# A change to a kernel

A Trainium2 kernel in raw Bass. Each change is traced through the code before it is run; then its result is given, and at the end why.

## The inputs

From the reference program:

~~~python
kernel_name = 'mk_cond_resid_d2_seqx_r2_c85c95'
~~~

The reference program's inputs, by name, type and shape:

~~~text
x: float32 [8, 512, 512]
cond_1024: float32 [8, 512]
L0_cond_base_layer: float32 [512, 512]
L0_cond_w1: float32 [512, 512]
L0_cond_b1: float32 [512]
L0_cond_w2: float32 [512, 8192]
L0_cond_b2: float32 [8192]
L0_cond_ln_g: float32 [512]
L0_cond_ln_b: float32 [512]
L1_cond_router_W: float32 [1024, 8]
L1_cond_router_bias: float32 [8]
L1_cond_w1: float32 [512, 1024]
L1_cond_w3: float32 [512, 1024]
L1_cond_w2: float32 [1024, 512]
L1_cond_W1e: float32 [8, 512, 512]
L1_cond_W2e: float32 [8, 512, 512]
~~~

## The kernel

This version passes the check below. Parts that the changes do not touch are left out, as marked.

~~~python
from contextlib import ExitStack
import concourse.bass as bass
from concourse import mybir
ALU = mybir.AluOpType
ACT = mybir.ActivationFunctionType
F32 = mybir.dt.float32
F32R = mybir.dt.float32r
I32 = mybir.dt.int32
U32 = mybir.dt.uint32
AX = mybir.AxisListType.X
ds = bass.ds
P = 128
TOPK = 2
LN_EPS = 1e-5
GATE_EPS = 1e-9
CH = 512
ROW, EROW, LAST = range(3)
COLS = 3
def build(nc, x, cond, base, cw1, cb1, cw2, cb2, ln_g, ln_b, rw, rb, w1, w3, w2, w1e, w2e, out):
    NB, T, D = x.shape
    KC = D // P
    TT = T // P
    HS = w1.shape[1]
    HC = HS // P
    E, _, HE = w1e.shape
    RK = cw2.shape[1] // (2 * D)
    N = NB * T
    NT = N // P
    GR = TT * P
# ... lines 30 to 32 left out
    PIECES = (2 * KC * HS + HC * D) // PIECE
    GROUPS_MAX = (N * TOPK + E * (GR - 1)) // GR
    SURE = N * TOPK // GR
    TAB = -(-(GROUPS_MAX + 1) // 8) * 8
    assert NB == 8 and T == D == HE == CH and TT == KC == 4 and E == 8 and HS == 1024 and RK == 8
    EARLY = 2
# ... lines 39 to 41 left out
    LOW, SCORES, STACK = 32, 64, 96
    KS = 72
    GB = 2
    GT = GB * TT
# ... lines 46 to 54 stand in the diff
    ys_d = nc.dram_tensor("ys_d", (GROUPS_MAX * GR, D), F32, kind="Internal").ap()
    x_view = x.rearrange("b (t p) d -> p (b t) d", p=P)
    x1_view = x1_d.rearrange("(n p) d -> p n d", p=P)
    out_view = out.rearrange("b (t p) d -> p (b t) d", p=P)
# ... lines 59 to 64 left out
    def row_bc(v, parts):
        return v.rearrange("(a n) -> a n", a=1).broadcast_to([parts, v.shape[0]])
    with ExitStack() as ctx:
        def sb(name, shape, dt=F32, where=ctx):
            return where.enter_context(nc.sbuf_tensor(name, shape, dt))
        def sem(name):
            return ctx.enter_context(nc.semaphore(name))
        M = [ctx.enter_context(nc.psum_tensor(f"M{i}", [P, CH], F32)) for i in range(4)]
        K = [ctx.enter_context(nc.psum_tensor(f"K{i}", [P, CH], F32)) for i in range(2)]
        L = ctx.enter_context(nc.psum_tensor("L", [P, CH], F32))
        Rb = ctx.enter_context(nc.psum_tensor("Rb", [P, CH], F32))
        U = K
        V = [L, Rb]
        G = K + V
# ... lines 79 to 82 left out
        WP, TP, SP_, XWP = M[2], M[3], L, Rb
        with ExitStack() as st:
            w2c = sb("w2c", [P, RING, KC, CC], F32, st)
            with ExitStack() as z:
# ... lines 87 to 94 left out
            XTB = sb("XTB", [P, KC, RK, 2, NB], F32, st)
        with ExitStack() as st:
# ... lines 97 to 99 left out
        with ExitStack() as st:
            sb("piece_hold", [P, KC * QC], F32, st)
            stkb = sb("stkb", [KS, D], F32R, st)
        with ExitStack() as st:
# ... lines 104 to 109 stand in the diff
            bh = sb("bh", [P, KC, D], F32R, st)
            bl = sb("bl", [P, KC, D], F32R, st)
            xtok = sb("xtok", [P, TT, D], F32, st)
            x1tok5 = sb("x1tok5", [P, TT, D], F32, st)
        w2h = sb("w2h", [P, HC, D], F32R)
        w2l = sb("w2l", [P, HC, D], F32R)
# ... lines 116 to 123 left out
        pos_all = sb("pos_all", [P, NT * TOPK])
        pos_int = sb("pos_int", [P, NT * TOPK], I32)
        ypos = sb("ypos", [P, NT * TOPK], I32)
        gate_all = sb("gate_all", [P, NT * TOPK])
        pos_fix = sb("pos_fix", [P, TT * TOPK], I32)
# ... lines 129 to 136 left out
        with ExitStack() as st:
# ... lines 138 to 143 left out
            msk = sb("msk", [P, GT, TOPK, E], F32, st)
            tk = sb("tk", [P, GT, TOPK, E], F32, st)
            sg = sb("sg", [P, GT * TOPK], F32, st)
            mkE = sb("mkE", [P, E, GT + 2], F32, st)
            pre = sb("pre", [P, E, GT + 2], F32, st)
            keep = sb("keep", [P, E, GT + 2], F32, st)
            at = sb("at", [P, E, GT + 1], F32, st)
        tw = sb("tw", [P, 12, E])
        twi = sb("twi", [P, 4, E], I32)
# ... lines 153 to 159 stand in the diff
        x1h = sb("x1h", [P, KC, T], F32R)
        x1l = sb("x1l", [P, KC, T], F32R)
        with ExitStack() as st:
            with ExitStack() as z:
                XW = sb("XW", [P, D], F32, z)
# ... lines 165 to 167 left out
            with ExitStack() as z:
# ... lines 169 to 172 left out
        with ExitStack() as st:
            hg = sb("hg", [P, 2, T], F32, st)
            yo = sb("yo", [P, TT, D], F32, st)
        slf = sb("slf", [P, 2, T])
        gTh = sb("gTh", [P, 2, T], F32R)
        gTl = sb("gTl", [P, 2, T], F32R)
# ... lines 179 to 207 left out
        with ExitStack() as st:
# ... lines 209 to 216 left out
            hTl = sb("hTl", [P, KC, GR], F32R, st)
            e2raw = sb("e2raw", [P, KC, D], F32, st)
        with ExitStack() as st:
            xres = sb("xres", [P, TT, D], F32, st)
# ... lines 221 to 228 stand in the diff
        w2c_in = [sem(f"w2c_in{i}") for i in range(RING)]
        wraw_in = [sem(f"wraw_in{i}") for i in range(2)]
        base_in = [sem(f"base_in{k}") for k in range(KC)]
        consts = sem("consts")
        waited = {e.engine: sem(f"waited_{n}") for n, e in
                  (("sp", nc.sync), ("pool", nc.gpsimd), ("dve", nc.vector), ("act", nc.scalar), ("pe", nc.tensor))}
# ... lines 235 to 250 left out
        xw_out = sem("xw_out")
# ... lines 252 to 258 left out
        sb_in = [sem(f"sb_in{i}") for i in range(2)]
# ... lines 260 to 294 left out
        pad_out = sem("pad_out")
        tabs = sem("tabs")
        dt_ = sem("dt")
        dy = sem("dy")
# ... lines 299 to 306 stand in the diff
                self.g_lo = sem(f"g_lo_{tag}")
# ... lines 308 to 313 stand in the diff
        xr_in = sem("xr_in")
        xt_f = sem("xt_f")
        xg_hi = sem("xg_hi")
        xg_lo = sem("xg_lo")
# ... lines 318 to 322 left out
        e2_lo = sem("e2_lo")
# ... lines 324 to 328 left out
        y_sb = sem("y_sb")
        y_out = [sem(f"y_out{i}") for i in range(2)]
        xq_in = sem("xq_in")
        xq_turned = sem("xq_turned")
        xres_in = sem("xres_in")
        xf_hi = sem("xf_hi")
        xf_lo = sem("xf_lo")
        pos_f = sem("pos_f")
        y_in = sem("y_in")
        gate_f = sem("gate_f")
        acc = sem("acc")
        comb = sem("comb")
# ... lines 341 to 357 left out
        K_USES = [("x", 0, 0), ("x", 0, 1), ("x", 0, 3)] + [("x", b, t) for b in range(1, NB) for t in range(TT)]
# ... lines 359 to 363 left out
        def k_free(eng, kind, b, t):
            n = K_AT[kind, b, t] - 2
            if n >= 0:
                was, wb, wt = K_USES[n]
# ... lines 368 to 379 left out
        def value(eng, col, at_, hi, lo=0):
            alone(eng)
            return eng.value_load(tab_i[0:1, ds(at_ * COLS + col, 1)], min_val=lo, max_val=hi)
        H_FREE, Y_FREE, YO_FREE = 2, KC, 16
        def groups(eng, body):
            last = value(eng, LAST, 0, GROUPS_MAX - 1, 1)
# ... lines 386 to 389 left out
        def alone(eng):
            eng.sem_inc(waited[eng.engine], 1)
        def acc_before(m):
            return m * (2 * TT) if isinstance(m, int) and m <= 1 else m * (2 * TT) - TT
        def first(b):
            return isinstance(b, int) and b == 0
# ... lines 396 to 408 left out
        def ffn_act(act, ffn, b, none, after={}, amid={}):
            for h in range(HC):
                n = b * HC + h
                act.wait_ge(ffn.u_ps, n + 1)
                if h >= 2 or not none:
                    act.wait_ge(ffn.g_lo, n - 1)
                nc.scalar.activation(slf[:, h % 2], U[h % 2][:], ACT.Silu).then_inc(ffn.silu, 1)
                if h in amid:
                    amid[h]()
                act.wait_ge(ffn.g_f, n + 1)
                before(act, ffn, b, h, none)
                nc.scalar.copy(gTh[:, h % 2], slf[:, h % 2]).then_inc(ffn.g_hi, 1)
                if h in after:
                    after[h]()
        def ffn_dve(dve, ffn, b, after={}, amid={}):
            for h in range(HC):
                n = b * HC + h
                dve.wait_ge(ffn.silu, n + 1)
                dve.wait_ge(ffn.v_ps, n + 1)
                nc.vector.tensor_tensor(slf[:, h % 2], V[h % 2][:], slf[:, h % 2], ALU.mult).then_inc(ffn.g_f, 1)
                if h in amid:
                    amid[h]()
                dve.wait_ge(ffn.g_hi, n + 1)
                nc.vector.tensor_tensor(gTl[:, h % 2], slf[:, h % 2], gTh[:, h % 2].bitcast(F32),
                                        ALU.subtract).then_inc(ffn.g_lo, 1)
                if h in after:
                    after[h]()
        def load_piece(sp, n):
# ... lines 437 to 439 left out
            if n % 3 < 2:
                src = (w1, w3)[n % 3].rearrange("(k p) c -> p k c", p=P)[:, :, n // 3 * QC:(n // 3 + 1) * QC]
# ... lines 442 to 446 left out
        def ranks(g):
            if g == NG - 1:
                return M[TT - 1][:, 0:(GT + 1) * E]
            at_ = 2 * GT * E + (g % 2) * (GT + 1) * E
            return Rb[:, at_:at_ + (GT + 1) * E]
# ... lines 452 to 457 stand in the diff
                sp.dma_start(dst, src).then_inc(small_in, 16)
            for t in range(TT):
                sp.dma_start(xtok[:, t], x_view[:, t, :]).then_inc(x_in[t], 16)
# ... lines 461 to 469 left out
            def load_x(b, t):
                home, landed, _ = x_home(b)
# ... lines 472 to 558 left out
            def load_rows(g):
                row = value(sp, ROW, g, E * REGION - GR)
                rows = xs_d[ds(row, GR), :].rearrange("(n t) (j f) -> j t n f", t=32, j=4)
# ... lines 562 to 587 left out
            last = value(sp, LAST, 0, GROUPS_MAX - 1, SURE - 1)
# ... lines 589 to 605 left out
            def load_quarters(b):
                alone(sp)
                rows = quarters(b + F0)
                for j in range(4):
                    sp.dma_start(xq[32 * j:32 * j + 32].rearrange("p t i f -> p (t i) f"), rows[j]).then_inc(xq_in, 16)
            load_quarters(0)
            store_y(last, 0)
            store_y(last, 1)
            sp.wait_ge(acc, TT)
            sp.wait_ge(x1_out[HELD], 32)
            sp.dma_start(xres[:], x1_view[:, HELD * TT:(HELD + 1) * TT, :]).then_inc(xres_in, 16)
            sp.wait_ge(xq_turned, TT)
            load_quarters(1)
            sp.wait_ge(comb, TT)
            sp.dma_start(out_view[:, KEPT * TT:(KEPT + 1) * TT, :], total[:]).then_inc(out_st, 16)
            sp.wait_ge(acc, acc_before(1) + TT)
            sp.dma_start(xres[:], x1_view[:, F0 * TT:(F0 + 1) * TT, :]).then_inc(xres_in, 16)
            sp.wait_ge(comb, 2 * TT)
            sp.dma_start(out_view[:, HELD * TT:(HELD + 1) * TT, :], total[:]).then_inc(out_st, 16)
            def fblock(b, ends):
                sp.wait_ge(acc, acc_before(b + 1) + TT)
# ... lines 627 to 633 stand in the diff
                sp.dma_start(out_view[:, ds(b * TT + (F0 - 1) * TT, TT), :], total[:]).then_inc(out_st, 16)
                for t in range(TT if ends else 0):
                    sp.wait_ge(comb, (b + 2) * TT + t + 1)
                    sp.dma_start(out_view[:, (b + F0) * TT + t:(b + F0) * TT + t + 1, :], total[:, t:t + 1]).then_inc(out_st, 16)
            with sp.Fori(1, NF - 1) as b:
                fblock(b, False)
            fblock(NF - 1, True)
            sp.wait_ge(out_st, 16 * (NB - 1 + TT))
        @block.gpsimd
        def _(pool):
            nc.gpsimd.memset(ident[:], 0.0).then_inc(consts, 1)
            nc.gpsimd.memset(ones[:], 1.0).then_inc(consts, 1)
            pool.wait_ge(consts, 2)
            nc.gpsimd.affine_select(out=ident[:], in_=ident[:], compare_op=ALU.not_equal, fill=1.0, base=0,
                                    pattern=[[-1, P]], channel_multiplier=1).then_inc(consts, 1)
            pool.wait_ge(base_lo, KC)
            nc.gpsimd.affine_select(out=upper[:], in_=ones[:], compare_op=ALU.is_gt, fill=0.0, base=0,
                                    pattern=[[1, P]], channel_multiplier=-1).then_inc(consts, 1)
            nc.gpsimd.iota(iota8[:], pattern=[[1, E]], base=0, channel_multiplier=0,
                           allow_small_or_imprecise_dtypes=True).then_inc(consts, 1)
# ... lines 654 to 673 left out
            def load_factors(home, blocks, landed):
                alone(pool)
                for rows, src in (((0, RK), xwh_rows), ((RK, 2 * RK), xwh_rows), ((2 * RK, 3 * RK), xwl_rows),
                                  ((LOW, LOW + RK), xwh_rows)):
                    pool.dma_start(home[rows[0]:rows[1]], src[1][:, blocks]).then_inc(landed, 16)
            pool.wait_ge(xw_hi, 1)
            alone(pool)
            pool.dma_start(xwh_d, XWh[:]).then_inc(xw_out, 16)
            pool.wait_ge(xw_lo, 1)
            alone(pool)
            pool.dma_start(xwl_d, XWl[:]).then_inc(xw_out, 16)
            pool.wait_ge(consts, 17)
            pool.wait_ge(xw_out, 32)
            load_factors(SB, slice(0, EARLY), sb_in[0])
            load_factors(SBx, slice(EARLY, NB), sb_in[1])
            for b in range(NB):
                pool.wait_ge(pos_rdy, b // GB + 1)
                x1_ready(pool, b)
                alone(pool)
                for t in range(TT):
                    for k in range(TOPK):
                        c = (b * TT + t) * TOPK + k
# ... lines 696 to 701 stand in the diff
            pool.wait_ge(ys_zero, 16 * (GROUPS_MAX - SURE))
            for s in range(2):
                pool.wait_ge(y_out[s], last * 16 + (16 + YO_FREE))
            pool.wait_ge(y_ps, last * TT + (TT + Y_FREE))
            alone(pool)
            def gather(b, m):
                nc.gpsimd.tensor_copy(pos_fix[:], ypos[:, ds(b * (TT * TOPK), TT * TOPK)]).then_inc(pos_f, 1)
                pool.wait_ge(pos_f, m + 1)
                if not (isinstance(m, int) and m == 0):
                    pool.wait_ge(comb, m * TT)
                alone(pool)
                for c in range(TT * TOPK):
# ... lines 714 to 716 left out
                    ).then_inc(y_in, 16)
                pool.wait_ge(y_in, (m + 1) * (16 * TT * TOPK))
            gather(KEPT, 0)
# ... lines 720 to 723 left out
        def _(act):
# ... lines 725 to 821 left out
            def cut_e1(g, m):
# ... lines 823 to 826 left out
                nc.scalar.copy(e1h[:, :, cols], e1raw[:, :, cols]).then_inc(e1_hi, 1)
            def cut_e2(g, m):
                act.wait_ge(e2_in, g * 16 + 16)
                act.wait_ge(y_ps, g * TT + Y_FREE)
                nc.scalar.copy(e2h[:, m], e2raw[:, m]).then_inc(e2_hi, 1)
            def cut_x(g, t):
                act.wait_ge(xt_f, g * TT + t + 1)
                if first(g):
                    act.wait_ge(S.v_ps, 2 * HC)
                else:
                    act.wait_ge(h_ps, g * KC)
                nc.scalar.copy(x1h[:, :, t * P:(t + 1) * P], xt[:, t % 2]).then_inc(xg_hi, 1)
            def gelu(g, m):
                act.wait_ge(h_ps, g * KC + m + 1)
                act.wait_ge(ht_lo, g * KC + (m - 1 + H_FREE))
                nc.scalar.activation(hg[:, m % 2], G[m][:], ACT.Gelu).then_inc(h_g, 1)
                act.wait_ge(h_g, g * KC + m + 1)
                act.wait_ge(y_ps, g * TT + Y_FREE)
                nc.scalar.copy(hTh[:, m], hg[:, m % 2]).then_inc(ht_hi, 1)
            def keep_y(g, t):
# ... lines 847 to 855 stand in the diff
            first_rows = {HC - 1: lambda: (cut_x(0, 0), cut_x(0, 1))}
            first_e1 = {2: lambda: (cut_e1(0, 0), cut_e1(0, 1)), 3: lambda: (cut_e1(0, 2), cut_e1(0, 3))}
            ffn_act(act, S, 1, False, first_e1, first_rows)
            act.sem_inc(y_sb, Y_FREE)
            cut_x(0, 2)
            cut_x(0, 3)
            act.wait_ge(S.g_lo, 2 * HC)
            nc.scalar.activation(gelu_on[:], iotap[:], ACT.Gelu).then_inc(a0, 1)
            def pass_group(g, n):
# ... lines 865 to 876 left out
                gelu(g, 3)
                if n is not None:
                    cut_e1(n, 3)
# ... lines 880 to 903 stand in the diff
                n[0] += 1
                ins.then_inc(dt_, 1)
                dve.wait_ge(dt_, n[0])
            tt, ts, red = nc.vector.tensor_tensor, nc.vector.tensor_scalar, nc.vector.tensor_reduce
            cnt, nt, ends, past, rows, t9 = (tw[:, i] for i in (0, 1, 2, 3, 4, 9))
            col = [tab[:, i:i + 1] for i in range(COLS)]
            tmp = [tw[:, 10, i:i + 1] for i in range(2)]
            link(nc.vector.scalar_tensor_tensor(out=cnt, in0=iota8[:], scalar=-float(REGION), in1=taken[:],
                                                op0=ALU.mult, op1=ALU.add))
            link(ts(twi[:, 0], cnt, float(GR - 1), None, ALU.add))
            link(ts(twi[:, 0], twi[:, 0], 9, None, ALU.logical_shift_right))
            link(nc.vector.tensor_copy(nt, twi[:, 0]))
            link(nc.vector.tensor_tensor_scan(ends, ones[:, 0:E], nt, 0.0, ALU.mult, ALU.add))
            link(ts(past, ends, iotap[:, 0:1], None, ALU.is_le))
            link(red(tmp[1], past, AX, ALU.add))
            link(ts(col[EROW], tmp[1], float(E - 1), float(KC), ALU.min, ALU.mult))
            link(ts(rows, nt, -float(GR), float(REGION), ALU.mult, ALU.add))
            link(tt(rows, rows, past, ALU.mult))
# ... lines 922 to 928 left out
        def rows_in_ys(dve):
            n = [0]
            def link(ins):
                n[0] += 1
                ins.then_inc(dy, 1)
                dve.wait_ge(dy, n[0])
            tt, ts = nc.vector.tensor_tensor, nc.vector.tensor_scalar
# ... lines 936 to 942 left out
        def gate_weights(dve):
            n = [0]
            def link(ins):
                n[0] += 1
                ins.then_inc(gates, 1)
                dve.wait_ge(gates, n[0])
            tt, ts = nc.vector.tensor_tensor, nc.vector.tensor_scalar
# ... lines 950 to 962 left out
        def _(dve):
            tt, ts = nc.vector.tensor_tensor, nc.vector.tensor_scalar
            n0 = [0]
            def link(ins):
                n0[0] += 1
                ins.then_inc(d0, 1)
                dve.wait_ge(d0, n0[0])
# ... lines 970 to 984 left out
            def st_lo(b):
                dve.wait_ge(s_hi, b + 1)
                rows = slice(LOW, LOW + RK)
# ... lines 988 to 1228 left out
            for t in range(TT):
                dve.wait_ge(S.sum_ps, t + 1)
                for j in range(4):
                    own = x1tok[i][:, t].rearrange("p (j c f) -> p j c f", j=4, c=KC)[:, j]
                    ins = nc.vector.scalar_tensor_tensor(
# ... lines 1234 to 1269 left out
            last = groups(dve, pass_group)
            def prepare(b, m):
                nc.vector.tensor_copy(gate_fix[:], gate_all[:, ds(b * (TT * TOPK), TT * TOPK)]).then_inc(gate_f, 1)
                dve.wait_ge(gate_f, m + 1)
                dve.wait_ge(xres_in, m * 16 + 16)
                if not first(m):
                    dve.wait_ge(out_st, m * 16)
            def fused(t, part, scale, n, done_):
                if n is not None:
                    dve.wait_ge(acc, n)
                    ins = nc.vector.scalar_tensor_tensor(out=total[:, t], in0=part, scalar=scale, in1=total[:, t],
                                                         op0=ALU.mult, op1=ALU.add)
                else:
                    for j in range(4):
                        ins = nc.vector.scalar_tensor_tensor(
# ... lines 1285 to 1287 left out
                            op0=ALU.mult, op1=ALU.add)
                ins.then_inc(done_, 1)
            def add_shared(t, of, n, done_):
                if isinstance(of, int) and of == 0:
                    dve.wait_ge(S.sum_ps, TT + t + 1)
                else:
                    dve.wait_ge(F.sum_ps, of * TT - 2 * TT + (t + 1))
                fused(t, M[t][:], 1.0 / 3, n, done_)
# ... lines 1296 to 1339 stand in the diff
        def _(pe):
            mm = nc.tensor.matmul
            def mm3(o, ah, al, bh_, bl_, start, stop):
                mm(o, ah, bh_, start=start, stop=False)
                mm(o, ah, bl_, start=False, stop=False)
                return mm(o, al, bh_, start=False, stop=stop)
            def turn8(dst, at_, src, k):
                return nc.tensor.transpose(dst[:, at_ + k * 8:at_ + (k + 1) * 8], src[:, k * P:(k + 1) * P], ident[0:8, 0:8])
            def xtr_part(b, t, c):
# ... lines 1349 to 1353 left out
                bank = k_bank("x", b, t)
                last_mm = nc.tensor.transpose(bank[:, c * P:(c + 1) * P], home[:, t, c * P:(c + 1) * P], ident[:])
                if c == KC - 1:
                    last_mm.then_inc(xt_ps, 1)
# ... lines 1358 to 1360 left out
            def base_half(b, t, half, between=lambda n: None):
# ... lines 1362 to 1374 left out
                rows = slice(t * P, (t + 1) * P)
                for i in range(2):
# ... lines 1377 to 1381 left out
                    last_mm = mm(bank[:], xh[:, c, rows], bl[:, c], start=False, stop=(c == KC - 1 and b < EARLY))
# ... lines 1383 to 1385 left out
            def pair(t, c, between=lambda n: None):
                xh, xl = xT[0]
                rows = slice(t * P, (t + 1) * P)
# ... lines 1389 to 1396 left out
                last_mm = mm(M[t][:], xh[:, c, rows], bl[:, c], start=False, stop=(c == KC - 1))
# ... lines 1398 to 1412 left out
            def scores(b):
# ... lines 1414 to 1420 left out
                for k in range(KC):
                    mm(s_bank(b)[0:STACK, :], SA[:, k, b], xh[:, k], start=(k == 0), stop=False)
                    last_mm = mm(s_bank(b)[0:STACK, :], SA[:, k, b], xl[:, k], start=False, stop=(k == KC - 1))
# ... lines 1424 to 1571 left out
            def ffn(S, b, xh, xl, banks, x_ready, sum_free, w13_ready=lambda h, i: None, w2_ready=lambda h: None, ups_first=False,
                    before_sums=lambda: None):
                def sums(h):
                    pe.wait_ge(S.g_lo, b * HC + h + 1)
                    w2_ready(h)
                    for t in range(TT):
                        if h == 0:
                            sum_free(t)
                        rows = slice(t * P, (t + 1) * P)
                        s_ = h % 2
                        last_mm = mm3(M[t][:], gTh[:, s_, rows], gTl[:, s_, rows], w2h[:, h], w2l[:, h], h == 0, h == HC - 1)
                        if h == HC - 1:
                            last_mm.then_inc(S.sum_ps, 1)
                    if h < HC - 1:
                        last_mm.then_inc(S.o_ps, 1)
                for h in range(HC):
                    n = b * HC + h
                    if h >= 2 or banks is None:
                        pe.wait_ge(S.silu, n - 1)
                        pe.wait_ge(S.g_f, n - 1)
                    part, cols = h * P // QC, slice(h * P % QC, h * P % QC + P)
                    for i, (bank, s_) in enumerate(((U[h % 2], S.u_ps), (V[h % 2], S.v_ps))):
                        w13_ready(h, i)
                        if h < 2 and banks is not None:
                            banks(h, i)
                        for k in range(KC):
                            if h == 0 and i == 0:
                                x_ready(k)
                            last_mm = mm3(bank[:], w13h[:, i, part, k, cols], w13l[:, i, part, k, cols], xh[:, k], xl[:, k],
                                          k == 0, k == KC - 1)
                        last_mm.then_inc(s_, 1)
                    if ups_first and h == HC - 2:
                        continue
                    if ups_first and h == HC - 1:
                        sums(HC - 3)
                    if h == 1:
                        before_sums()
                    if h > 0:
                        sums(h - 1)
                sums(HC - 1)
# ... lines 1612 to 1627 left out
            def mm1(g):
                pe.wait_ge(xg_lo, g * TT + TT)
                for m in range(KC):
# ... lines 1631 to 1633 left out
                    for k in range(KC):
                        last_mm = mm3(G[m][:], e1h[:, k, cols], e1l[:, k, cols], x1h[:, k], x1l[:, k], k == 0, k == KC - 1)
                    last_mm.then_inc(h_ps, 1)
            def mm2(g):
                for m in range(KC):
                    pe.wait_ge(ht_lo, g * KC + (m + 1 + H_FREE))
                    pe.wait_ge(e2_lo, g * KC + m + 1)
                    for t in range(TT):
                        if m == 0:
                            pe.wait_ge(h_g, g * KC + t + 1)
                        rows = slice(t * P, (t + 1) * P)
                        last_mm = mm3(G[t][:], hTh[:, m, rows], hTl[:, m, rows], e2h[:, m], e2l[:, m], m == 0, m == KC - 1)
                        if m == KC - 1:
                            last_mm.then_inc(y_ps, 1)
            pe.sem_inc(y_ps, Y_FREE)
            pe.wait_ge(tab_in, 16)
            pe.wait_ge(S.silu, 2 * HC)
            pe.wait_ge(S.g_f, 2 * HC)
            def pass_group(g, n):
# ... lines 1653 to 1667 stand in the diff
_OUTS = [((8, 512, 512), 'float32')]
def kernel(**inputs):
    import numpy as _np
    import concourse.bacc as _bacc
# ... lines 1672 to 1675 left out
    for name in _INS:
        a = _np.ascontiguousarray(inputs[name])
        arrays[f"in_{name}_dram"] = a
        args.append(nc.dram_tensor(f"in_{name}_dram", a.shape, _mybir.dt.from_np(a.dtype), kind="ExternalInput").ap())
    for i, (shape, dtype) in enumerate(_OUTS):
        dt = _mybir.dt.from_np(_np.dtype(dtype))
        args.append(nc.dram_tensor(f"out_{i}_dram", shape, dt, kind="ExternalOutput").ap())
# ... lines 1683 to 1686 left out
~~~

## The check

Each version is built for the chip and then run in the instruction-level simulator with its race detector on. The run must end, and the outputs must be finite and agree with the reference within bounds. A version can fail by a data race, a semaphore race, a deadlock, NaN or inf, wrong values, a read of memory that it has not written, or a refusal by the build. The simulator fills memory that was never written with NaN and refuses most reads of bytes that still belong to an earlier tile.

## Change 1, to the kernel above

~~~diff
--- before.py
+++ after.py
@@ -46,9 +46,15 @@
     NG = NB // GB
     NF = NB - 2
     HELD, KEPT = 0, 1
+    NP = 7
+    HT = T // 2
+    UP1_A, SUM_2, DIF_3, SUM_1, UP1_B, UP3_B, DIF_4, UP3_A = range(8)
+    STREAMED = (1, 2, 3, 5, 6, 7)
+    SPLIT = float(2 ** 12 + 1)
     F0 = 2
     xwh_d = nc.dram_tensor("xwh_d", (P, D), F32R, kind="Internal").ap()
     xwl_d = nc.dram_tensor("xwl_d", (P, D), F32R, kind="Internal").ap()
+    wide_d = nc.dram_tensor("wide_d", (len(STREAMED), P, 2 * NP * 2 * P), F32, kind="Internal").ap()
     x1_d = nc.dram_tensor("x1_d", (N, D), F32, kind="Internal").ap()
     xs_d = nc.dram_tensor("xs_d", (E * REGION, D), F32, kind="Internal").ap()
     tab_d = nc.dram_tensor("tab_d", (TAB, COLS), I32, kind="Internal").ap()
@@ -104,6 +110,15 @@
             sb("ring_hold", [P, 2 * KC * CC + KC * QC], F32, st)
             SBx = sb("SBx", [KS, NB - EARLY, D], F32R, st)
         xtok_b = w2c[:, 0, 2:4, :].rearrange("p k (u d) -> p (k u) d", u=2)
+        with ExitStack() as st:
+            wide = [sb(f"wide{i}", [P, 2, NP, 2, P], F32R, st) for i in range(4)]
+            parts = sb("parts", [P, 8, 2, P], F32, st)
+        with ExitStack() as st:
+            cuts = [sb(f"cuts{i}", [P, 2, NP, 2, P], F32, st) for i in range(4)]
+        with ExitStack() as st:
+            sb("wide_hold", [P, 4 * 2 * NP * 2 * P], F32, st)
+            xsum = sb("xsum", [P, 2, 2, HT], F32, st)
+            vv = sb("vv", [P, 2, T], F32, st)
         w13h = sb("w13h", [P, 2, HS // QC, KC, QC], F32R)
         w13l = sb("w13l", [P, 2, HS // QC, KC, QC], F32R)
         with ExitStack() as st:
@@ -153,7 +168,8 @@
         step = sb("step", [P, NT * TOPK])
         slots = sb("slots", [P, NT * TOPK])
         tab_i = sb("tab_i", [1, TAB * COLS], I32)
-        sb("route_hold", [P, 704])
+        xdif = sb("xdif", [P, 2, HT])
+        sb("route_hold", [P, 704 - 2 * HT])
         with ExitStack() as st:
             SA = sb("SA", [P, KC, NB, STACK], F32R, st)
             SB = sb("SB", [KS, 2, D], F32R, st)
@@ -221,8 +237,27 @@
             total = sb("total", [P, TT, D], F32, st)
             x1raw = sb("x1raw", [P, KC, TT, P], F32, st)
             xq = sb("xq", [P, TT, 4, P], F32, st)
-            sb("sum_hold", [P, 5, CH * 2], F32, st)
+            xmh, xml = [sb("xmh0", [P, 2, HT], F32R, st)], [sb("xml0", [P, 2, HT], F32R, st)]
+            wide.append(sb("wide4", [P, 2, NP, 2, P], F32R, st))
+            m1s = sb("m1s", [P, HT], F32, st)
+            sb("sum_hold", [P, HT], F32, st)
             yb = sb("yb", [P, TT * TOPK, D], F32, st)
+            for i in (1, 2):
+                xmh.append(sb(f"xmh{i}", [P, 2, HT], F32R, st))
+                xml.append(sb(f"xml{i}", [P, 2, HT], F32R, st))
+        def halves(v, c):
+            return v[:, c].rearrange("p (k n) -> p k n", k=2)
+        def raw(k, n):
+            return x1raw[:, 2 * k:2 * k + 2, 2 * n:2 * n + 2].rearrange("p k t n -> p k (t n)")
+        XM = [(halves(x1h, 0), halves(x1l, 0), raw(0, 0), 4), (halves(x1h, 1), halves(x1l, 1), xsum[:, 1], 6),
+              (xmh[0][:], xml[0][:], raw(0, 1), 7), (halves(x1h, 2), halves(x1l, 2), xsum[:, 0], 5),
+              (halves(x1h, 3), halves(x1l, 3), raw(1, 0), 4), (xmh[1][:], xml[1][:], xdif[:], 8),
+              (xmh[2][:], xml[2][:], raw(1, 1), 4)]
+        MADE, MIXES = 8, 7
+        def place(i):
+            return G[i // 2][:, i % 2 * HT:i % 2 * HT + HT]
+        def home_of(h):
+            return {0: 0, 4: 1, 1: 2, 5: 2, 2: 3, 6: 3, 3: 4, 7: 4}[h]
         small_in = sem("small_in")
         net_in = sem("net_in")
         late_in = sem("late_in")
@@ -299,8 +334,9 @@
         ys_zero = sem("ys_zero")
         class Ffn:
             def __init__(self, tag):
-                self.u_ps = sem(f"u_ps_{tag}")
-                self.v_ps = sem(f"v_ps_{tag}")
+                if tag == "s":
+                    self.u_ps = sem(f"u_ps_{tag}")
+                    self.v_ps = sem(f"v_ps_{tag}")
                 self.silu = sem(f"silu_{tag}")
                 self.g_f = sem(f"g_f_{tag}")
                 self.g_hi = sem(f"g_hi_{tag}")
@@ -308,6 +344,12 @@
                 self.o_ps = sem(f"o_ps_{tag}")
                 self.sum_ps = sem(f"sum_ps_{tag}")
         S, F = Ffn("s"), Ffn("f")
+        prod_ps = sem("prod_ps")
+        m1_sb = sem("m1_sb")
+        mixed = sem("mixed")
+        wide_in = [sem(f"wide_in{i}") for i in range(3)]
+        raw_in, RAW_0 = sb_in[1], 64
+        wide_out, WIDE_0 = xw_out, 32
         gates = sem("gates")
         tab_out = sem("tab_out")
         tab_in = sem("tab_in")
@@ -452,6 +494,7 @@
         CHOSEN_IN, RANK_IN = (2, 3, 5), (3, 4, 6)
         PIECE_AT = {(6, 1): 0, (7, 4): 1}
         PIECE_AFTER = {0: (3, 4), 1: (5, 6), 2: (7, 8), 3: (9,), 4: (10,), 5: (11,)}
+        WIDE_DONE = 17 + 8 * HC
         @block.sync
         def _(sp):
             for dst, src in ((craw[:], cond), (lng[:], row_bc(ln_g, 8)), (lnb[:], row_bc(ln_b, 8))):
@@ -627,7 +670,7 @@
                 alone(sp)
                 sp.dma_start(xres[:], x1_view[:, ds(b * TT + F0 * TT, TT), :]).then_inc(xres_in, 16)
                 if not ends:
-                    sp.wait_ge(xq_turned, b * TT + TT)
+                    sp.wait_ge(xq_turned, b * MADE + TT)
                     load_quarters(b + 1)
                 sp.wait_ge(comb, (b + 2) * TT)
                 alone(sp)
@@ -696,6 +739,38 @@
                         pool.indirect_dma_start(
                             out=xs_d, out_offset=bass.IndirectOffsetOnAxis(ap=pos_int[:, c:c + 1].bitcast(U32), axis=0),
                             in_=x1tok[b][:, t, :], in_offset=None).then_inc(scat[b], 16)
+            n_p = [17]
+            def link(ins):
+                n_p[0] += 1
+                ins.then_inc(consts, 1)
+                pool.wait_ge(consts, n_p[0])
+            pool.wait_ge(raw_in, RAW_0)
+            pool.wait_ge(S.v_ps, 2 * HC)
+            stored = {}
+            for i, h in enumerate((3, 5, 6, 7, 1, 2, 0, 4)):
+                alone(pool)
+                for at_, w, k in ((UP1_A, w1, 0), (UP1_B, w1, 1), (UP3_A, w3, 0), (UP3_B, w3, 1)):
+                    pool.dma_start(parts[:, at_], w.rearrange("(k p) c -> p k c", p=P)[:, 2 * k:2 * k + 2, h * P:(h + 1) * P]
+                                   ).then_inc(raw_in, 16)
+                pool.wait_ge(raw_in, RAW_0 + 64 * (i + 1))
+                for to, a, b, op in ((SUM_1, UP3_A, UP3_B, ALU.add), (SUM_2, SUM_1, UP1_A, ALU.subtract),
+                                     (DIF_3, UP1_A, UP3_A, ALU.subtract), (DIF_4, UP1_B, SUM_2, ALU.subtract)):
+                    link(nc.gpsimd.tensor_tensor(parts[:, to], parts[:, a], parts[:, b], op))
+                slot = {0: 0, 4: 1}.get(h, 2 + i % 2)
+                if slot in stored:
+                    pool.wait_ge(wide_out, WIDE_0 + 16 * stored[slot])
+                hi, lo, all_ = wide[slot][:, 0], wide[slot][:, 1], parts[:, 0:NP]
+                big, less = cuts[slot][:, 0], cuts[slot][:, 1]
+                link(nc.gpsimd.tensor_scalar(big, all_, SPLIT, None, ALU.mult))
+                link(nc.gpsimd.tensor_tensor(less, big, all_, ALU.subtract))
+                link(nc.gpsimd.tensor_tensor(hi, big, less, ALU.subtract))
+                link(nc.gpsimd.tensor_tensor(lo, all_, hi.bitcast(F32), ALU.subtract))
+                if h in STREAMED:
+                    alone(pool)
+                    pool.dma_start(wide_d[STREAMED.index(h)], wide[slot][:].rearrange("p a i k c -> p (a i k c)").bitcast(F32)
+                                   ).then_inc(wide_out, 16)
+                    stored[slot] = len(stored) + 1 if slot not in stored else max(stored.values()) + 1
+            assert n_p[0] == WIDE_DONE
             pool.wait_ge(tab_in, 16)
             last = value(pool, LAST, 0, GROUPS_MAX - 1, 1)
             pool.wait_ge(tabs, 3)
@@ -847,9 +922,12 @@
                 act.wait_ge(y_ps, g * TT + (t + 1 + Y_FREE))
                 act.wait_ge(y_out[t // 2], g * 16 + YO_FREE)
                 nc.scalar.copy(yo[:, t], G[t][:]).then_inc(y_sb, 1)
-            def cut_x1(b):
-                for c in range(KC):
-                    nc.scalar.copy(x1h[:, c], x1raw[:, c].rearrange("p t n -> p (t n)")).then_inc(xf_hi, 1)
+            def cut_x1(b, i, free=True):
+                hi, _, of, made = XM[i]
+                act.wait_ge(xq_turned, b * MADE + made)
+                if free:
+                    act.wait_ge(prod_ps, b * (NP * HC) + (i + 1 - NP))
+                nc.scalar.copy(hi, of).then_inc(xf_hi, 1)
             after = {h: lambda h=h: [cut_piece(n) for n in PIECE_AFTER[h]] for h in PIECE_AFTER}
             after[6] = cut_kept
             ffn_act(act, S, 0, True, after)
@@ -880,24 +958,57 @@
                     for t in range(TT):
                         cut_x(n, t)
                 else:
-                    act.wait_ge(xq_turned, TT)
                     act.wait_ge(h_ps, g * KC + KC)
-                    cut_x1(0)
+                    act.wait_ge(e2_lo, g * KC + KC)
+                    for i in range(NP):
+                        cut_x1(0, i, False)
                 for t in range(TT):
                     keep_y(g, t)
             last = groups(act, pass_group)
-            def fblock(b):
-                if first(b):
-                    for s in range(2):
-                        act.wait_ge(y_out[s], last * 16 + (16 + YO_FREE))
-                else:
-                    act.wait_ge(xq_turned, b * TT + TT)
-                    act.wait_ge(F.v_ps, b * HC)
-                    cut_x1(b)
-                ffn_act(act, F, b, first(b))
-            fblock(0)
-            with act.Fori(1, NF) as b:
-                fblock(b)
+            def load_wide(h):
+                alone(act)
+                act.dma_start(wide[home_of(h)][:].rearrange("p a i k c -> p (a i k c)").bitcast(F32), wide_d[STREAMED.index(h)]
+                              ).then_inc(wide_in[home_of(h) - 2], 16)
+            for s_ in range(2):
+                act.wait_ge(y_out[s_], last * 16 + (16 + YO_FREE))
+            act.wait_ge(wide_out, WIDE_0 + 16 * len(STREAMED))
+            load_wide(3)
+            def end_gate(b, h):
+                act.wait_ge(mixed, b * (MIXES * HC) + (MIXES * h + MIXES))
+                nc.scalar.activation(slf[:, h % 2], slf[:, h % 2], ACT.Silu).then_inc(F.silu, 1)
+            def split_gate(b, h):
+                act.wait_ge(F.g_f, b * HC + (h + 1))
+                if h >= 2:
+                    act.wait_ge(F.o_ps, b * (HC - 1) + (h - 1))
+                elif not first(b):
+                    act.wait_ge(*((F.o_ps, b * (HC - 1)) if h == 0 else (F.sum_ps, b * TT)))
+                nc.scalar.copy(gTh[:, h % 2], slf[:, h % 2]).then_inc(F.g_hi, 1)
+            def fblock(b, ends):
+                for h in range(HC):
+                    none = first(b) and h == 0
+                    was = (b, h - 1) if h > 0 else (b - 1, HC - 1)
+                    if not none:
+                        end_gate(*was)
+                        if was[1] in (1, 2, 3):
+                            load_wide(was[1] + 4)
+                        if was[1] in (5, 6, 7) and not (ends and h > 0):
+                            load_wide(was[1] - 4)
+                    act.wait_ge(prod_ps, b * (NP * HC) + (NP * h + 2))
+                    nc.scalar.copy(m1s[:], place(0)).then_inc(m1_sb, 1)
+                    if not none:
+                        split_gate(*was)
+                    if h == 0 and not first(b):
+                        for i in (5, 6):
+                            cut_x1(b, i)
+                    if h == HC - 1 and not ends:
+                        for i in range(5):
+                            cut_x1(b + 1, i)
+            fblock(0, False)
+            with act.Fori(1, NF - 1) as b:
+                fblock(b, False)
+            fblock(NF - 1, True)
+            end_gate(NF - 1, HC - 1)
+            split_gate(NF - 1, HC - 1)
         def tables(dve):
             n = [0]
             def link(ins):
@@ -1296,44 +1407,124 @@
             def add_expert(t, k, n, done_):
                 c = t * TOPK + k
                 fused(t, yb[:, c], gate_fix[:, c:c + 1], n, done_)
-            def start_sum(b, m):
-                prepare(b, m)
-                for t in range(TT):
+            def start_sum(m, ts_):
+                for t in ts_:
                     add_shared(t, m, None, acc)
-            def end_sum(m):
-                dve.wait_ge(y_in, m * (16 * TT * TOPK) + 16 * TT * TOPK)
-                for k in range(TOPK):
-                    for t in range(TT):
-                        add_expert(t, k, acc_before(m) + (k * TT + t + 1), acc if k == 0 else comb)
-            def whole_sum(b, m, ends):
-                prepare(b, m)
-                dve.wait_ge(y_in, (m + 1) * (16 * TT * TOPK))
-                for k in range(TOPK):
-                    for t in range(TT):
-                        add_expert(t, k, acc_before(m) + t + 1 if k > 0 else None, ends if k > 0 else acc)
-            def turn_block(b):
-                dve.wait_ge(xq_in, b * 64 + 64)
-                if not first(b):
-                    dve.wait_ge(xf_hi, b * KC)
-                for t in range(TT):
-                    nc.vector.transpose(x1raw[:, :, t].rearrange("p c (i n) -> p i c n", i=4),
-                                        xq[:, t].rearrange("p i (c f) -> p i c f", c=KC)).then_inc(xq_turned, 1)
-            def cut_block(b):
-                for c in range(KC):
-                    dve.wait_ge(xf_hi, b * KC + c + 1)
-                    tt(x1l[:, c], x1raw[:, c].rearrange("p t n -> p (t n)"), x1h[:, c].bitcast(F32),
-                       ALU.subtract).then_inc(xf_lo, 1)
-            turn_block(0)
-            cut_block(0)
-            start_sum(KEPT, 0)
-            ffn_dve(dve, F, 0, {2: lambda: end_sum(0), 3: lambda: turn_block(1), 5: lambda: whole_sum(HELD, 1, comb)})
-            cut_block(1)
-            start_sum(F0, 2)
+            def end_sum(m, n):
+                if isinstance(n, int) and n == 0:
+                    dve.wait_ge(y_in, m * (16 * TT * TOPK) + 16 * TT * TOPK)
+                k, t = divmod(n, TT)
+                add_expert(t, k, acc_before(m) + (k * TT + t + 1), acc if k == 0 else comb)
+            def whole_sum(b, m, n, ends):
+                k, t = divmod(n, TT)
+                if n == 0:
+                    prepare(b, m)
+                    dve.wait_ge(y_in, (m + 1) * (16 * TT * TOPK))
+                add_expert(t, k, acc_before(m) + t + 1 if k > 0 else None, ends if k > 0 else acc)
+            def turn_tile(b, t):
+                if t == 0:
+                    dve.wait_ge(xq_in, b * 64 + 64)
+                    if not first(b):
+                        dve.wait_ge(xf_hi, b * NP)
+                nc.vector.transpose(x1raw[:, :, t].rearrange("p c (i n) -> p i c n", i=4),
+                                    xq[:, t].rearrange("p i (c f) -> p i c f", c=KC)).then_inc(xq_turned, 1)
+            def mix_x(b, i):
+                dve.wait_ge(xq_turned, b * MADE + (TT + i))
+                to, a, c = ((xsum[:, 0], raw(0, 1), raw(0, 0)), (xsum[:, 1], raw(1, 1), xsum[:, 0]),
+                            (raw(0, 1), raw(1, 1), raw(0, 1)), (xdif[:], raw(1, 0), xsum[:, 1]))[i]
+                tt(to, a, c, ALU.subtract).then_inc(xq_turned, 1)
+            def cut_x1(b, i):
+                hi, lo, of, _ = XM[i]
+                dve.wait_ge(xf_hi, b * NP + (i + 1))
+                tt(lo, of, hi.bitcast(F32), ALU.subtract).then_inc(xf_lo, 1)
+            def mix(b, h, i, to, other):
+                dve.wait_ge(prod_ps, b * (NP * HC) + (NP * h + min(i // 2 * 2 + 2, NP)))
+                tt(to, place(i), other, ALU.add).then_inc(mixed, 1)
+            def end_gate(b, h):
+                dve.wait_ge(mixed, b * (MIXES * HC) + (MIXES * h + 4))
+                mix(b, h, 6, slf[:, h % 2, HT:T], slf[:, h % 2, HT:T])
+            def by_silu(b, h):
+                dve.wait_ge(F.silu, b * HC + (h + 1))
+                tt(slf[:, h % 2], vv[:, h % 2], slf[:, h % 2], ALU.mult).then_inc(F.g_f, 1)
+            def fblock(b, work):
+                for h in range(HC):
+                    none = first(b) and h == 0
+                    was = (b, h - 1) if h > 0 else (b - 1, HC - 1)
+                    s1, s2 = slf[:, h % 2, 0:HT], slf[:, h % 2, HT:T]
+                    v1, v2 = vv[:, h % 2, 0:HT], vv[:, h % 2, HT:T]
+                    todo = work.get(h, {})
+                    if not none:
+                        end_gate(*was)
+                    todo.get("first", lambda: None)()
+                    if not none:
+                        by_silu(*was)
+                    todo.get("second", lambda: None)()
+                    if not none:
+                        split_gate(*was)
+                    dve.wait_ge(m1_sb, b * HC + (h + 1))
+                    mix(b, h, 1, s2, m1s[:])
+                    dve.wait_ge(mixed, b * (MIXES * HC) + (MIXES * h + 1))
+                    mix(b, h, 2, v1, s2)
+                    dve.wait_ge(mixed, b * (MIXES * HC) + (MIXES * h + 2))
+                    mix(b, h, 3, v2, v1)
+                    mix(b, h, 3, s2, s2)
+                    todo.get("third", lambda: None)()
+                    mix(b, h, 4, s1, m1s[:])
+                    dve.wait_ge(mixed, b * (MIXES * HC) + (MIXES * h + 3))
+                    mix(b, h, 5, v1, v1)
+                    todo.get("last", lambda: None)()
+            def split_gate(b, h):
+                dve.wait_ge(F.g_hi, b * HC + (h + 1))
+                tt(gTl[:, h % 2], slf[:, h % 2], gTh[:, h % 2].bitcast(F32), ALU.subtract).then_inc(F.g_lo, 1)
+            def all_of(*calls):
+                def run():
+                    for f, *a in calls:
+                        f(*a)
+                return run
+            for t in range(TT):
+                turn_tile(0, t)
+            dve.wait_ge(consts, WIDE_DONE)
+            for i in range(4):
+                mix_x(0, i)
+            for i in range(NP):
+                cut_x1(0, i)
+            prepare(KEPT, 0)
+            start_sum(0, range(TT))
+            ends_0 = [(end_sum, 0, n) for n in range(2 * TT)]
+            held = [(whole_sum, HELD, 1, n, comb) for n in range(2 * TT)]
+            turns_1 = [(turn_tile, 1, t) for t in range(TT)]
+            mix_1 = [(mix_x, 1, i) for i in range(4)]
+            fblock(0, {2: {"third": all_of(*ends_0[0:2]), "last": all_of(*ends_0[2:4])},
+                       3: {"third": all_of(*ends_0[4:6]), "last": all_of(*ends_0[6:8])},
+                       4: {"third": all_of(*turns_1[0:2]), "last": all_of(*turns_1[2:4])},
+                       5: {"third": all_of(*mix_1[0:2]), "last": all_of(*mix_1[2:4])},
+                       6: {"third": all_of(*held[0:2]), "last": all_of(*held[2:8])},
+                       7: {"third": all_of((cut_x1, 1, 0), (cut_x1, 1, 1)), "last": all_of((cut_x1, 1, 2), (cut_x1, 1, 3))}})
+            def head(b):
+                return {0: {"first": all_of((cut_x1, b, 4)), "third": all_of((cut_x1, b, 5)),
+                            "last": all_of((cut_x1, b, 6), (prepare, b + (F0 - 1), b + 1), (start_sum, b + 1, (0, 1)))},
+                        1: {"second": all_of((start_sum, b + 1, (2,))), "third": all_of((start_sum, b + 1, (3,)))}}
             with dve.Fori(1, NF - 1) as b:
-                ffn_dve(dve, F, b, {2: lambda: end_sum(b + 1), 4: lambda: turn_block(b + 1)})
-                cut_block(b + 1)
-                start_sum(b + F0, b + 2)
-            ffn_dve(dve, F, NF - 1, {2: lambda: end_sum(NF), HC - 3: lambda: whole_sum(NF - 1 + F0, NF + 1, acc)})
+                ends = [(end_sum, b + 1, n) for n in range(2 * TT)]
+                fblock(b, {**head(b),
+                           **{h: {"third": all_of((turn_tile, b + 1, h - 2)), "last": all_of(*ends[2 * h - 4:2 * h - 2])}
+                              for h in range(2, 6)},
+                           6: {"third": all_of((mix_x, b + 1, 0), (mix_x, b + 1, 1)),
+                               "last": all_of((mix_x, b + 1, 2), (mix_x, b + 1, 3))},
+                           7: {"third": all_of((cut_x1, b + 1, 0), (cut_x1, b + 1, 1)),
+                               "last": all_of((cut_x1, b + 1, 2), (cut_x1, b + 1, 3))}})
+            ends = [(end_sum, NF, n) for n in range(2 * TT)]
+            whole = [(whole_sum, NF - 1 + F0, NF + 1, n, acc) for n in range(2 * TT)]
+            fblock(NF - 1, {**head(NF - 1),
+                            2: {"third": all_of(*ends[0:2]), "last": all_of(*ends[2:4])},
+                            3: {"third": all_of(*ends[4:6]), "last": all_of(*ends[6:8])},
+                            6: {"third": all_of(*whole[0:2]), "last": all_of(*whole[2:4])},
+                            7: {"third": all_of(*whole[4:6])}})
+            end_gate(NF - 1, HC - 1)
+            by_silu(NF - 1, HC - 1)
+            split_gate(NF - 1, HC - 1)
+            for f, *a in whole[6:8]:
+                f(*a)
             for t in range(TT):
                 add_shared(t, NF + 1, acc_before(NF + 1) + (TT + t + 1), comb)
         @block.tensor
@@ -1653,15 +1844,52 @@
                 mm1(g)
                 mm2(g)
             last = groups(pe, pass_group)
-            def banks_f(h, i):
-                t = G.index((U, V)[i][h])
-                pe.wait_ge(y_sb, last * TT + (t + 1 + Y_FREE))
-            def fblock(b):
-                ffn(F, b, x1h, x1l, banks_f if first(b) else None, lambda k: pe.wait_ge(xf_lo, b * KC + k + 1),
-                    lambda t: pe.wait_ge(acc, t + 1 if first(b) else acc_before(b + 1) + (t + 1)))
-            fblock(0)
-            with pe.Fori(1, NF) as b:
-                fblock(b)
+            def down(b, h, ts_):
+                pe.wait_ge(F.g_lo, b * HC + (h + 1))
+                for t in ts_:
+                    if h == 0:
+                        pe.wait_ge(acc, t + 1 if first(b) else acc_before(b + 1) + (t + 1))
+                    rows, s_ = slice(t * P, (t + 1) * P), h % 2
+                    last_mm = mm3(M[t][:], gTh[:, s_, rows], gTl[:, s_, rows], w2h[:, h], w2l[:, h], h == 0, h == HC - 1)
+                    if h == HC - 1:
+                        last_mm.then_inc(F.sum_ps, 1)
+                    elif t == TT - 1:
+                        last_mm.then_inc(F.o_ps, 1)
+            def free(b, h, bank):
+                if first(b) and h == 0:
+                    pe.wait_ge(y_sb, last * TT + (bank + 1 + Y_FREE))
+                else:
+                    pe.wait_ge(mixed, b * (MIXES * HC) + (MIXES * (h - 1) + (1, 4, 6, 7)[bank]))
+            def product(b, h, i):
+                if h == 0:
+                    pe.wait_ge(xf_lo, b * NP + (i + 1))
+                if i % 2 == 0:
+                    free(b, h, i // 2)
+                hi, lo, w = *XM[i][0:2], wide[home_of(h)]
+                for k in range(2):
+                    last_mm = mm3(place(i), w[:, 0, i, k], w[:, 1, i, k], hi[:, k], lo[:, k], k == 0, k == 1)
+                last_mm.then_inc(prod_ps, 1)
+            def wide_ready(b, h):
+                if home_of(h) < 2:
+                    return
+                j, n = home_of(h) - 2, (0 if h < 4 else 1) + (1 if home_of(h) == 4 else 0)
+                if not (first(b) and n == 0):
+                    pe.wait_ge(wide_in[j], b * 32 + 16 * n)
+            def fblock(b, ends):
+                for h in range(HC):
+                    none = first(b) and h == 0
+                    was = (b, h - 1) if h > 0 else (b - 1, HC - 1)
+                    wide_ready(b, h)
+                    for i in range(NP):
+                        product(b, h, i)
+                        if not none and i >= NP - 2:
+                            down(*was, (0, 1) if i == NP - 2 else (2, 3))
+            pe.wait_ge(consts, WIDE_DONE)
+            fblock(0, False)
+            with pe.Fori(1, NF - 1) as b:
+                fblock(b, False)
+            fblock(NF - 1, True)
+            down(NF - 1, HC - 1, range(TT))
 _INS = ['x', 'cond_1024', 'L0_cond_base_layer', 'L0_cond_w1', 'L0_cond_b1', 'L0_cond_w2', 'L0_cond_b2', 'L0_cond_ln_g',
         'L0_cond_ln_b', 'L1_cond_router_W', 'L1_cond_router_bias', 'L1_cond_w1', 'L1_cond_w3', 'L1_cond_w2',
         'L1_cond_W1e', 'L1_cond_W2e']
~~~

### Trace

1. The hunks in order.
   - Constants, and DRAM `wide_d` (6 slabs).
   - SBUF overlays: `wide[0..3]`+`parts`, `cuts`, and `xsum`/`vv` behind `wide_hold`, all ahead of `w13h`.
   - `xdif` is taken from `route_hold`. `xmh`/`xml`, `wide4` and `m1s` go into the final overlay, with tables `XM`, `place`, `home_of`.
   - Semaphores: `u_ps`/`v_ps` for "s" only. New are `prod_ps`, `m1_sb`, `mixed`, `wide_in[3]`. `raw_in` is `sb_in[1]` and `wide_out` is `xw_out`. `WIDE_DONE` = 81.
   - sync: `xq_turned` stride becomes 8.
   - gpsimd: builds seven weight combinations for each of 8 `h`, stores six.
   - ACT, DVE, PE: the final blocks are rewritten as seven half-width products.

2. Is the algebra right? Take A11, A12, A21, A22 = `UP1_A`, `UP1_B`, `UP3_A`, `UP3_B`. `SUM_1`=A21+A22, `SUM_2`=SUM_1−A11, `DIF_3`=A11−A21, `DIF_4`=A12−SUM_2. On x: T1=B12−B11, T2=B22−T1, T3=B22−B12, and `xdif`=B21−T2. The mixes give s1=P0+P4, s2=P0+P1+P3+P6, v1=P0+P1+P2+P5, v2=P0+P1+P2+P3. That is the Winograd scheme with one sign folded into `xdif`. It closes.

3. Space of the weight overlay. One `wide` is 2·7·2·128 = 3584 words, four are 14336, and `parts` is 2048, so 16384 words. `w13h` and `w13l` are 8192 each, also 16384. The pool waits `S.v_ps, 2 * HC` before its first write there, so PE's reads of w13 are over. `xsum` and `vv` cover `parts`; DVE writes them only after `dve.wait_ge(consts, WIDE_DONE)`. In the last overlay 512+512+3584+256+256 = 5120, the old `sum_hold`. `xmh1` starts at word 17408. The neighbours' lines are left out in part, but the added `act.wait_ge(e2_lo, ...)` fits `e2raw` lying there. No fault is shown.

4. Splitting in place: `cuts[slot]` and `wide[slot]` start at the same base with equal sizes. `hi` = big−less lands over `big`, and `lo` = all−hi over `less`, element on element, each behind a `link` wait. Count: 17 + 8·(4+4) = 81 = `WIDE_DONE`. Closed.

5. PSUM banks. Bank 0 holds products 0 and 1. ACT copies `place(0)` after `prod_ps` ≥ 7h+2, and DVE reads `place(1)` after `m1_sb`, so the two readers do not meet. PE reuses banks at mixed 7(h−1)+1, +4, +6, +7, matching mixes {1}, {2,3,3}, {4,5}, {6}. The second product's start clears only written bits over the bank; the first product of the bank is already complete. Closed.

6. Gate chain for h=2 in block 0: `end_gate(0,1)` waits mixed 11, writes s2, mixed becomes 14, ACT silu waits 14. `by_silu` waits silu 2. ACT `split_gate(0,1)` waits g_f 2; for `h >= 2` it waits o_ps h−1. At h=0 of block 1, `o_ps` ≥ 7 covers `down(0,6)`; at h=1, `sum_ps` ≥ 4 covers `down(0,7)`. `m1s` is rewritten only after all seven earlier mixes. Closed.

7. x cuts. Block b+1, i=4 waits prod_ps 56(b+1)−2, the fifth product of h=7; i=5,6 wait 56(b+1)−1 and 56(b+1). `turn_tile(b+1)` waits `xf_hi` 7(b+1), so all hi cuts of block b have read the old tiles. Block totals of `xq_turned` are 4+4=8, matching `MADE`. Closed.

8. Does anything deadlock? At h=0 DVE's last slot waits sum_ps for t=0,1; PE issues those after product 5, whose xf_lo comes from `cut_x1(b,5)` in "third". t=2,3 come after product 6, whose cut precedes `prepare` on DVE. `acc` totals 8, 12, then +8 each, ending at 52 before m=7, agreeing with `acc_before`. No cycle.

9. Wide reloads. Slots 2 and 3 end with h=1 and h=2, their homes. `load_wide(5)` follows mixed of h=1 complete; PE waits wide_in[0] ≥ 16. Slot 4 takes 3, 7, 3, at 16, 32, 48; PE waits 16, 32, then 48 in block 1. At most one load per semaphore is in flight. Closed.

10. Stores to `wide_d`. The order is h = 3,5,6,7,1,2,0,4 with slots 2,3,2,3,2,3,0,1. `wide_out` starts at 32.
   - i=0: the slot-2 store is issued, `stored[2]`=1.
   - i=1: the slot-3 store is issued, `stored[3]`=2. Nothing has waited for the first.
   - i=2: `pool.wait_ge(wide_out, WIDE_0 + 16 * stored[slot])` waits 48. Both stores may be in flight and would bring it to 64.
   - i=3 waits 64 with the third store also issued; i=4 waits 80 with the fourth; i=5 waits 96 with the fifth.

11. Does something else prove store 1 complete by i=2? The `raw_in` wait covers the `parts` loads only, and the `link` waits cover gpsimd arithmetic only. Both stores use one queue, but the Trainium skill's DMA page says the 16 engines finish independently and that two DMAs in flight on one semaphore can fill each other's count. So 48 can be reached with increments of store 2 while store 1 still reads `wide[2]`.

12. What follows the wait is `tensor_scalar(big, ...)` into `cuts[2]`, the bytes store 1 reads. The wait is thus ambiguous, and the overwrite it guards is not ordered. Elsewhere the code keeps a semaphore per slot (`y_out[i]`, `wide_in[i]`, `scat[b]`) or waits for the full sum, as ACT does with `WIDE_0 + 16 * len(STREAMED)`. Here neither holds.

13. Weighing: algebra, banks, counts and the later handshakes close. The open place is the shared `wide_out` with partial waits, met four times from i=2 on. The forecast is a semaphore race reported there. The remaining doubt is whether the detector takes same-queue stores as completing in order; then the version would pass.

Verdict before the run: it fails with a semaphore race (chance of passing: 35 in 100).

### Result

The version passed the check.

## Why change 1 passed

A near version failed with a data race:

~~~text
RaceCondition: Single-core race (core 0)
READ(slf) without proper synchronization with prior op WRITE(slf) which is DVE instruction #718, but this READ is only synchronized with DVE instructions through #717.
Prior Instruction I-3215 : DVE TensorTensor wait:S[prod_ps]>=4 out=[dt.float32@slf_set+256:[[1024, 128], [1, 256]]] in=[dt.float32@K1_set+256:[[512, 128], [1, 256]], dt.float32@slf_set+256:[[1024, 128], [1, 256]]] op=AluOpType.add  update:S[mixed]++1
[cut]
~~~

From that version to this one:

~~~diff
--- before.py
+++ after.py
@@ -1442,4 +1442,5 @@
                 tt(to, place(i), other, ALU.add).then_inc(mixed, 1)
             def end_gate(b, h):
+                dve.wait_ge(mixed, b * (MIXES * HC) + (MIXES * h + 4))
                 mix(b, h, 6, slf[:, h % 2, HT:T], slf[:, h % 2, HT:T])
             def by_silu(b, h):
~~~

The tightest place is `s2`, finished in two passes one trip apart. In a trip the seven increments of `mixed` go to mixes 1, 2, 3, 3, 4, 5 and, in `end_gate`, 6. The fourth, `mix(b, h, 3, s2, s2)`, writes `slf[:, h % 2, HT:T]`, and `end_gate` reads and rewrites those bytes. The last earlier DVE wait on `mixed` asks only for `MIXES * h + 3`, and `mix` waits only on `prod_ps`, a PE count. The added `dve.wait_ge(mixed, b * (MIXES * HC) + (MIXES * h + 4))` covers the fourth write.

Without it the near version failed over a write of the first trip. The prior instruction, I-3215, waits `prod_ps` >= 4, takes K1+256 and `slf`+256 and writes `slf`+256: that is the fourth mix for b = 0, h = 0. Synchronisation reached only #717, one before the blamed #718, so likely the `v2` mix with its count of 3. The reader is likely `end_gate(0, 0)`, whose id the message does not give. The deciding rule comes from the message: to the detector a same-engine read after write on VectorE needs a wait or an explicit drain, and the Vector engine page agrees that the DRAIN is no fence.

On a chip. No chip run of this version is shown, and a pass in the simulator leaves that open.

The trace in hindsight. Step 11 went wrong: "The `raw_in` wait covers the `parts` loads only". The loads are issued from the same Pool queue after the stores, and `pool.wait_ge(raw_in, RAW_0 + 64 * (i + 1))` takes their full count before the slot is rewritten. At i = 2 both earlier stores precede those loads. The DMA page says SWDGE increments on all 16 engines, and each is a strongly ordered write behind every earlier write of that engine. Both stores have therefore landed, and the `wide_out` count of 48 is not ambiguous. Step 12's "not ordered" falls with it. So do two remarks in step 10: "Nothing has waited for the first", since the `raw_in` wait at i = 1 already covers the first store, and "Both stores may be in flight", since the one at i = 2 comes before the slot wait. The passing version has no such fault; how the detector itself orders these stores is not shown.

Step 6 quoted "waits mixed 11" but never asked which write the 11 covers, so it passed over the riskiest read. The values in steps 6 and 8 to 10 recount correctly.

To carry over. When an update in place is split across loop trips on VectorE, number the increments and check that the later part waits for the one that wrote its operand. Before calling a shared SWDGE store count ambiguous, look for a full wait on DMAs issued later from that queue that use all 16 engines.
